# A change to a kernel

A Trainium2 kernel in raw Bass. Each change is traced through the code before it is run; then its result is given, and at the end why.

## The inputs

The reference program's inputs, by name, type and shape:

~~~text
x: float32 [128, 128, 256]
adj: int32 [128, 128, 128]
L0_gnn_weight: float32 [3, 256, 256]
L0_gnn_w_ih: float32 [768, 256]
L0_gnn_w_hh: float32 [768, 256]
L0_gnn_b_ih: float32 [768]
L0_gnn_b_hh: float32 [768]
L1_gnn_W: float32 [256, 256]
L1_gnn_a: float32 [1, 512]
~~~

## The kernel

This version passes the check below. Parts that the changes do not touch are left out, as marked.

~~~python
from contextlib import ExitStack
import concourse.bass as bass
from concourse import mybir
F32 = mybir.dt.float32
F32R = mybir.dt.float32r
F16 = mybir.dt.float16
I32 = mybir.dt.int32
ALU = mybir.AluOpType
ACT = mybir.ActivationFunctionType
AX_X = mybir.AxisListType.X
P = 128
D = 256
KC = D // P
GROUP = 4
T = GROUP * P
LAYERS = 3
GATES = 3 * KC
ALPHA = 0.2
EPS = 1e-5
MASKED = -1e30
HSCALE = 2048.0
PSCALE = 16384.0
STEPS = ("hn0", "r0", "in0", "z0", "hn1", "r1", "in1", "z1")
SIDE = {
# ... lines 25 to 55 left out
    (3, 7): [("attend", 0, 1, -1)],
    (4, 0): [("update", 1, 1, 1, 0), ("scores", 1, -1)],
    (4, 1): [("transpose", 1, 2, 0, 0)],
    (4, 2): [("split_state", 1, 2, 0, 0), ("softmax", 1, -1)],
    (4, 3): [("transpose", 1, 2, 1, 0), ("stats_gnn", 0, 1)],
    (4, 4): [("update", 0, 2, 0, 0), ("neighbours", 1, 2, 0, 0)],
    (4, 5): [("probs_transpose", 1, -1), ("split_state", 1, 2, 1, 0), ("apply_gnn", 0, 1)],
    (4, 6): [("neighbours", 1, 2, 1, 0), ("split_gnn", 0, 1)],
    (4, 7): [("gather", 1, 0, -1)],
    (5, 0): [("residual", 0, 0, 0), ("update", 0, 2, 1, 0)],
    (5, 1): [("first_transpose", 0, 0, 1), ("gather", 1, 1, -1)],
    (5, 2): [("attend", 1, 0, -1), ("neighbours", 0, 0, 0, 1), ("stats_gnn", 1, 1)],
    (5, 3): [("residual", 0, 1, 0), ("attend", 1, 1, -1)],
    (5, 4): [("first_transpose", 0, 1, 1), ("update", 1, 2, 0, 0)],
    (5, 5): [("neighbours", 0, 0, 1, 1), ("stats_att", 0, 0)],
    (5, 6): [("apply_gnn", 1, 1)],
    (5, 7): [("split_gnn", 1, 1), ("apply_att", 0, 0)],
}
SETUP_SIDE = {
    9: [("stats_gnn", 0)],
    17: [("stats_gnn", 1), ("apply_gnn", 0), ("split_gnn", 0)],
    21: [("first_transpose", 0, 0)],
    22: [("neighbours", 0, 0)],
    23: [("first_transpose", 0, 1)],
    24: [("neighbours", 0, 1)],
}
HEAD = [("apply_gnn", 1), ("split_gnn", 1)]
LAST_SLOT_SIDE = {
    (5, 0): [("residual", 0, 0, 0), ("update", 0, 2, 1, 0)],
    (5, 1): [("gather", 1, 1, -1), ("attend", 1, 0, -1)],
    (5, 2): [("residual", 0, 1, 0), ("stats_att", 0, 0)],
    (5, 3): [("attend", 1, 1, -1)],
    (5, 4): [("update", 1, 2, 0, 0), ("apply_att", 0, 0)],
    (5, 5): [("split_att", 0, 0), ("dots", 0, 0, 0)],
    (5, 6): [("dots", 0, 1, 0)],
    (5, 7): [("scores", 0, 0)],
}
TAIL = [("update", 1, 2, 1), ("residual", 1, 0), ("softmax", 0), ("residual", 1, 1), ("stats_att", 1),
        ("probs_transpose", 0), ("gather", 0, 0), ("gather", 0, 1), ("apply_att", 1), ("attend", 0, 0),
        ("split_att", 1), ("dots", 1, 0), ("dots", 1, 1), ("scores", 1), ("softmax", 1),
        ("attend", 0, 1), ("probs_transpose", 1), ("gather", 1, 0), ("gather", 1, 1), ("attend", 1, 0),
        ("attend", 1, 1)]
def per_group(p, a):
    return p * 2 + a + 1
def per_chunk(p, a, c):
    return p * 4 + 2 * a + c + 1
def per_graph(p, a, b):
    return p * 8 + 4 * a + b + 1
def per_gate(p, a, layer, c):
    return p * 12 + 4 * layer + 2 * a + c + 1
def per_later_layer(p, a, layer, c):
    return p * 8 + 4 * (layer - 1) + 2 * a + c + 1
def per_load(p):
    return p * 16 + 16
def wait_reached(engine, semaphore, count):
    if not (isinstance(count, int) and count < 1):
        engine.wait_ge(semaphore, count)
def graph_blocks(nc, x, adj, weight, w_ih, w_hh, b_ih, b_hh, att_w, att_a, out):
    graphs = x.shape[0]
    pairs = graphs // (2 * GROUP)
    assert x.shape[1:] == (P, D) and weight.shape[0] == LAYERS and graphs == pairs * 2 * GROUP
    ctx = ExitStack()
    with ctx:
        def sb(name, shape, dtype):
            return ctx.enter_context(nc.sbuf_tensor(name, shape, dtype))
        def sem(name):
            return ctx.enter_context(nc.semaphore(name))
        ident = sb("ident", [P, P], F32)
        wi_hi = sb("wi_hi", [P, LAYERS, KC, 3 * D], F32R)
        wi_lo = sb("wi_lo", [P, LAYERS, KC, 3 * D], F32R)
        wh_hi = sb("wh_hi", [P, KC, 3 * D], F32R)
        wh_lo = sb("wh_lo", [P, KC, 3 * D], F32R)
        wa_hi = sb("wa_hi", [P, KC, D], F32R)
        wa_lo = sb("wa_lo", [P, KC, D], F32R)
        c12 = sb("c12", [P, 2, D], F32)
        bih = sb("bih", [P, GATES], F32)
        bhh = sb("bhh", [P, GATES], F32)
        b_rz = sb("b_rz", [P, 4], F32)
# ... lines 134 to 136 left out
        def both(name, shape, dtype):
            return [sb(f"{name}{a}", shape, dtype) for a in range(2)]
# ... lines 139 to 149 left out
        def bank(name):
            return ctx.enter_context(nc.psum_tensor(name, [P, 512], F32))
        nb_bank, t_bank = bank("nb_bank"), bank("t_bank")
        KINDS = ("gnn", "att")
# ... lines 154 to 162 left out
        LN_STEPS = 10
# ... lines 164 to 170 left out
        def dram_group(view, index):
            return view[bass.ds(index, 1)].rearrange("n t b d -> (n t) b d")
        def exists(p):
            return not isinstance(p, int) or 0 <= p < pairs
        def load_gnn(sp, p, a):
            index = sp.snap(p * 2 + a)
            wait_reached(sp, relu_gnn_ready, per_group(p - 1, a))
            sp.dma_start(x_in[a][:], dram_group(x_v, index)).then_inc(x_in_loaded[a], 16)
            wait_reached(sp, adj_s_ready, per_group(p - 1, a))
            sp.dma_start(adj_in[a][:], dram_group(adj_v, index)).then_inc(adj_in_loaded[a], 16)
        def statistics(kind, source):
            for b in range(GROUP):
                last = nc.vector.bn_stats(stats[kind][:, b, :], source[:, b, :])
            last.then_inc(stats_ready[kind], 1)
        def stats_gnn(dve, p, a):
            dve.wait_ge(x_in_loaded[a], per_load(p))
            wait_reached(dve, ln_step["gnn"], (per_group(p, a) - 1) * LN_STEPS)
            statistics("gnn", x_in[a])
            dve.wait_ge(adj_in_loaded[a], per_load(p))
            wait_reached(dve, nb_done, per_gate(p - 1, a, 2, 1))
            nc.vector.tensor_scalar(adj_s[a][:], adj_in[a][:], 0.0, 1.0 / HSCALE, ALU.not_equal,
                                    ALU.mult).then_inc(adj_s_ready, 1)
        def split_gnn(dve, p, a):
            dve.wait_ge(first_h_hi_ready, per_group(p, a))
            for c in range(KC):
                last = nc.vector.scalar_tensor_tensor(h_lo[a][:, c], relu_gnn[:, :, c * P:(c + 1) * P], HSCALE,
                                                      h_hi[a][:, c], ALU.mult, ALU.subtract)
            last.then_inc(first_h_lo_ready, 1)
        def norm(kind, source, target, ready):
            rstd, shift = ln[kind][7], ln[kind][9]
            for b in range(GROUP):
                last = nc.scalar.activation(target[:, b, :], source[:, b, :], ACT.Relu,
                                            bias=shift[:, b:b + 1], scale=rstd[:, b:b + 1])
            last.then_inc(ready, 1)
        def apply_gnn(act, p, a):
            wait_reached(act, first_t_done, per_chunk(p, a, 0) - 1)
            wait_reached(act, first_h_lo_ready, per_group(p, a) - 1)
            act.wait_ge(ln_step["gnn"], per_group(p, a) * LN_STEPS)
            norm("gnn", x_in[a], relu_gnn, relu_gnn_ready)
            wait_reached(act, nb_done, per_gate(p - 1, a, 2, 1))
            act.wait_ge(relu_gnn_ready, per_group(p, a))
            for c in range(KC):
                last = nc.scalar.activation(h_hi[a][:, c], relu_gnn[:, :, c * P:(c + 1) * P], ACT.Copy,
                                            scale=HSCALE)
            last.then_inc(first_h_hi_ready, 1)
# ... lines 216 to 240 left out
        def products(bank_ap, terms, start=True, stop=True):
            todo = [m for w_hi, w_lo, d_hi, d_lo in terms for m in ((w_hi, d_hi), (w_hi, d_lo), (w_lo, d_hi))]
            for i, (w, d) in enumerate(todo):
                last = nc.tensor.matmul(bank_ap, w, d, start=start and i == 0,
                                        stop=stop and i == len(todo) - 1)
            return last
        def group_transposes(source, blocks, target=t_bank):
            for b in range(GROUP):
                last = nc.tensor.transpose(target[:, b * P:(b + 1) * P], blocks(source, b), ident[:])
            return last
        def first_transpose_pe(pe, p, a, c):
            pe.wait_ge(relu_gnn_ready, per_group(p, a))
            wait_reached(pe, first_ht_lo_ready, per_chunk(p, a, c) - 1)
            wait_reached(pe, x1_ready, per_chunk(p - 1, a, c))
            group_transposes(relu_gnn, lambda s, b: s[:, b, c * P:(c + 1) * P]).then_inc(first_t_done, 1)
        def neighbours_pe(pe, p, a, layer, c):
# ... lines 257 to 263 left out
            for b in range(GROUP):
                block_ap = nb_bank[:, b * P:(b + 1) * P]
                nc.tensor.matmul(block_ap, h_hi[a][:, c, b, :], adj_s[a][:, b, :], start=True, stop=False)
                last = nc.tensor.matmul(block_ap, h_lo[a][:, c, b, :], adj_s[a][:, b, :],
                                        start=False, stop=True)
            last.then_inc(nb_done, 1)
        def first_transpose_act(act, p, a, c):
            act.wait_ge(first_t_done, per_chunk(p, a, c))
            nc.scalar.activation(ht[a][:, c, :], t_bank[:], ACT.Copy)
            nc.scalar.activation(ht_hi[0][a][:, c, :], t_bank[:], ACT.Copy).then_inc(first_ht_hi_ready, 1)
        def neighbours_act(act, p, a, layer, c):
            act.wait_ge(nb_done, per_gate(p, a, layer, c))
            nc.scalar.activation(nb_hi[a][:, c, :], nb_bank[:], ACT.Copy).then_inc(nb_hi_ready, 1)
        def low_part(lo, whole, hi, ready):
            nc.vector.tensor_tensor(lo, whole, hi.bitcast(F32), ALU.subtract).then_inc(ready, 1)
        def first_transpose_dve(dve, p, a, c):
            dve.wait_ge(first_ht_hi_ready, per_chunk(p, a, c))
            low_part(ht_lo[0][a][:, c, :], t_bank[:], ht_hi[0][a][:, c, :], first_ht_lo_ready)
        def neighbours_dve(dve, p, a, layer, c):
            dve.wait_ge(nb_hi_ready, per_gate(p, a, layer, c))
            low_part(nb_lo[a][:, c, :], nb_bank[:], nb_hi[a][:, c, :], nb_lo_ready)
        with ExitStack() as setup:
            def tmp(name, shape, dtype=F32):
                return setup.enter_context(nc.sbuf_tensor(name, shape, dtype))
            raw_ih = tmp("raw_ih", [P, GATES, D])
            raw_hh = tmp("raw_hh", [P, GATES, D])
            raw_w = tmp("raw_w", [P, LAYERS, KC, D])
            raw_att = tmp("raw_att", [P, KC, D])
            att_col = tmp("att_col", [P, 2, KC])
            ih_hi = tmp("ih_hi", [P, KC, 3 * D], F32R)
            ih_lo = tmp("ih_lo", [P, KC, 3 * D], F32R)
            w_hi = tmp("w_hi", [P, LAYERS, KC, D], F32R)
            w_lo = tmp("w_lo", [P, LAYERS, KC, D], F32R)
            banks = [setup.enter_context(nc.psum_tensor(f"setup_bank{i}", [P, 512], F32)) for i in range(4)]
            LOADS = ("ih", "w", "hh", "att", "col", "bih", "bhh")
            loaded = {what: setup.enter_context(nc.semaphore(f"{what}_loaded")) for what in LOADS}
            ident_ready = setup.enter_context(nc.semaphore("ident_ready"))
            bank_full = setup.enter_context(nc.semaphore("bank_full"))
            hi_ready = setup.enter_context(nc.semaphore("hi_ready"))
            bank_read = setup.enter_context(nc.semaphore("bank_read"))
            bias_step = setup.enter_context(nc.semaphore("bias_step"))
            COLS = (slice(0, 2 * D), slice(2 * D, 3 * D))
            HALF = (slice(0, 3 * P), slice(3 * P, 6 * P))
            fills = [("ih", k, half) for k in range(KC) for half in range(2)]
            fills += [("w", (layer, k), 0) for layer in range(LAYERS) for k in range(KC)]
            transposed = len(fills)
            fills += [("wi", (0, k), part) for k in range(KC) for part in range(2)]
            fills += [("hh", k, part) for k in range(KC) for part in range(2)]
            fills += [("wi", (1, k), part) for k in range(KC) for part in range(2)]
            fills += [("att", k, 0) for k in range(KC)] + [("col", 0, 0)]
            fills += [("wi", (2, k), part) for k in range(KC) for part in range(2)]
            def setup_order(fill, side):
                for n, (what, where, which) in enumerate(fills):
                    fill(n, what, where, which)
                    for stage, *group in SETUP_SIDE.get(n, ()):
                        if stage in side:
                            side[stage](0, *group)
            def split_target(what, where, which):
                if what == "ih":
                    return ih_hi[:, where, HALF[which]], ih_lo[:, where, HALF[which]], 1.0
                if what == "w":
                    layer, e = where
                    return w_hi[:, layer, e, :], w_lo[:, layer, e, :], 1.0
                if what == "hh":
                    return wh_hi[:, where, COLS[which]], wh_lo[:, where, COLS[which]], (0.5 if which else 1.0)
                if what == "att":
                    return wa_hi[:, where, :], wa_lo[:, where, :], 1.0
                if what == "col":
                    return c12[:, 0, :], c12[:, 1, :], 1.0
                layer, k = where
                return wi_hi[:, layer, k, COLS[which]], wi_lo[:, layer, k, COLS[which]], 1.0
            with nc.Block() as block:
                @block.sync
                def _(sp):
                    sp.dma_start(raw_ih[:], w_ih.rearrange("(c p) e -> p c e", p=P)).then_inc(loaded["ih"], 16)
                    sp.dma_start(raw_w[:], weight.rearrange("l (c p) e -> p l c e", p=P)).then_inc(loaded["w"], 16)
                    load_gnn(sp, 0, 0)
                    sp.dma_start(raw_hh[:], w_hh.rearrange("(c p) e -> p c e", p=P)).then_inc(loaded["hh"], 16)
                    load_gnn(sp, 0, 1)
                    sp.dma_start(raw_att[:], att_w.rearrange("(c p) f -> p c f", p=P)).then_inc(loaded["att"], 16)
                    with nc.allow_non_contiguous_dma(reason="small vectors, once"):
                        sp.dma_start(att_col[:], att_a.rearrange("o (w k p) -> p (o w) k", w=2, p=P)).then_inc(loaded["col"], 16)
                        sp.dma_start(bih[:], b_ih.rearrange("(c p) -> p c", p=P)).then_inc(loaded["bih"], 16)
                        sp.dma_start(bhh[:], b_hh.rearrange("(c p) -> p c", p=P)).then_inc(loaded["bhh"], 16)
                @block.gpsimd
                def _(pool):
                    nc.gpsimd.memset(ident[:], 0.0).then_inc(ident_ready, 1)
                    nc.gpsimd.memset(quarter, 0.25)
                    nc.gpsimd.memset(per_d, 1.0 / D)
                    nc.gpsimd.memset(eps, EPS)
                    nc.gpsimd.memset(minus_half, -0.5).then_inc(ident_ready, 1)
                    pool.wait_ge(ident_ready, 2)
                    nc.gpsimd.affine_select(out=ident[:], in_=ident[:], compare_op=ALU.not_equal, fill=1.0, base=0,
                                            pattern=[[-1, P]], channel_multiplier=1).then_inc(ident_ready, 1)
                    setup_order(lambda *fill: None, {
                        "stats_gnn": lambda p, a: norm_factors(pool, "gnn", p, a, relu_gnn_ready)})
                @block.tensor
                def _(pe):
                    def fill(n, what, where, which):
                        bank = banks[n % 4]
                        if what != "wi":
                            pe.wait_ge(loaded[what], 16)
                        if n >= 4:
                            pe.wait_ge(bank_read, n - 3)
                        if what == "ih":
                            for j in range(3):
                                last = nc.tensor.transpose(bank[:, j * P:(j + 1) * P],
                                                           raw_ih[:, 3 * which + j, where * P:(where + 1) * P], ident[:])
                        elif what == "w":
                            layer, e = where
                            for j in range(KC):
                                last = nc.tensor.transpose(bank[:, j * P:(j + 1) * P],
                                                           raw_w[:, layer, j, e * P:(e + 1) * P], ident[:])
                        elif what == "hh":
                            for j in range(4 if which == 0 else 2):
                                last = nc.tensor.transpose(bank[:, j * P:(j + 1) * P],
                                                           raw_hh[:, 4 * which + j, where * P:(where + 1) * P], ident[:])
                        elif what == "att":
                            for j in range(KC):
                                last = nc.tensor.transpose(bank[:, j * P:(j + 1) * P],
                                                           raw_att[:, j, where * P:(where + 1) * P], ident[:])
                        elif what == "col":
                            for i in range(2):
                                for j in range(KC):
                                    last = nc.tensor.matmul(bank[:, i * D:(i + 1) * D],
                                                            att_col[:, i, j:j + 1].broadcast_to([P, P]),
                                                            raw_att[:, j, :], start=(j == 0), stop=(j == KC - 1))
                        else:
                            layer, k = where
                            cols = COLS[which]
                            pe.wait_ge(bank_read, transposed)
                            last = products(bank[:, 0:cols.stop - cols.start],
                                            [(w_hi[:, layer, e, k * P:(k + 1) * P], w_lo[:, layer, e, k * P:(k + 1) * P],
                                              ih_hi[:, e, cols], ih_lo[:, e, cols]) for e in range(KC)])
                        last.then_inc(bank_full, 1)
                    pe.wait_ge(ident_ready, 3)
                    setup_order(fill, {"first_transpose": lambda *which: first_transpose_pe(pe, *which),
                                       "neighbours": lambda p, a, c: neighbours_pe(pe, p, a, 0, c)})
                @block.scalar
                def _(act):
                    def fill(n, *which):
                        hi, _, scale = split_target(*which)
                        act.wait_ge(bank_full, n + 1)
                        nc.scalar.activation(hi, banks[n % 4][:, 0:hi.shape[-1]], ACT.Copy,
                                             scale=scale).then_inc(hi_ready, 1)
                    setup_order(fill, {"apply_gnn": lambda p, a: apply_gnn(act, p, a),
                                       "first_transpose": lambda *which: first_transpose_act(act, *which),
                                       "neighbours": lambda p, a, c: neighbours_act(act, p, a, 0, c)})
                @block.vector
                def _(dve):
                    def fill(n, *which):
                        hi, lo, scale = split_target(*which)
                        dve.wait_ge(hi_ready, n + 1)
                        if which[0] == "col":
                            nc.vector.tensor_copy(lo, banks[n % 4][:, D:2 * D]).then_inc(bank_read, 1)
                            return
                        nc.vector.scalar_tensor_tensor(lo, banks[n % 4][:, 0:lo.shape[-1]], scale, hi.bitcast(F32),
                                                       ALU.mult, ALU.subtract).then_inc(bank_read, 1)
                    setup_order(fill, {"stats_gnn": lambda p, a: stats_gnn(dve, p, a),
                                       "split_gnn": lambda p, a: split_gnn(dve, p, a),
                                       "first_transpose": lambda *which: first_transpose_dve(dve, *which),
                                       "neighbours": lambda p, a, c: neighbours_dve(dve, p, a, 0, c)})
                    for what in ("bih", "bhh"):
                        dve.wait_ge(loaded[what], 16)
                    nc.vector.tensor_tensor(b_rz[:], bih[:, 0:4], bhh[:, 0:4], ALU.add).then_inc(bias_step, 1)
                    dve.wait_ge(bias_step, 1)
                    nc.vector.tensor_scalar(b_rz[:], b_rz[:], 0.5, None, ALU.mult)
                    nc.vector.tensor_scalar(b_hn[:], bhh[:, 4:6], 0.5, None, ALU.mult)
        x_res = both("x_res", [P, GROUP, D], F32)
        adj_att = both("adj_att", [P, GROUP, P], I32)
# ... lines 434 to 438 left out
        dot_terms = sb("dot_terms", [P, GROUP, 2, D], F32)
        vt_hi = sb("vt_hi", [P, KC, T], F32R)
        vt_lo = sb("vt_lo", [P, KC, T], F32R)
        hn_b = [sb(f"hn_b{c}", [P, T], F32) for c in range(2)]
        tanh_r = [sb(f"tanh_r{c}", [P, T], F32) for c in range(2)]
        tanh_z = [sb(f"tanh_z{c}", [P, T], F32) for c in range(2)]
        n_pre = [sb(f"n_pre{c}", [P, T], F32) for c in range(2)]
        n_out = [sb(f"n_out{c}", [P, T], F32) for c in range(2)]
        diff = [sb(f"diff{c}", [P, T], F32) for c in range(2)]
        score = sb("score", [P, GROUP, P], F32)
        prob = sb("prob", [P, GROUP, P], F32)
        pt_hi = sb("pt_hi", [P, GROUP, P], F16)
        pt_lo = sb("pt_lo", [P, GROUP, P], F16)
        row_max = sb("row_max", [P, GROUP], F32)
        minus_max = sb("minus_max", [P, GROUP], F32)
        row_sum = sb("row_sum", [P, GROUP], F32)
        row_inv = sb("row_inv", [P, GROUP], F32)
        hn_bank, r_bank, in_bank, z_bank = bank("hn_bank"), bank("r_bank"), bank("in_bank"), bank("z_bank")
        w_bank, s_bank = bank("w_bank"), bank("s_bank")
        def after_gates(p):
            return isinstance(p, int) and p == pairs - 1
        def gather_bank(p, half):
            return r_bank if after_gates(p) and half == 1 else s_bank
        def attend_bank(p, half):
            return (z_bank, nb_bank)[half] if after_gates(p) else w_bank
        x_res_loaded = [sem(f"x_res_loaded{a}") for a in range(2)]
        adj_att_loaded = [sem(f"adj_att_loaded{a}") for a in range(2)]
        out_stored = [sem(f"out_stored{a}") for a in range(2)]
        hn_done, r_done, in_done, z_done = sem("hn_done"), sem("r_done"), sem("in_done"), sem("z_done")
        t_done, res_t_done = sem("t_done"), sem("res_t_done")
        gather_done, s2_done, probs_t_done, attend_done = (sem("gather_done"), sem("s2_done"), sem("probs_t_done"),
                                                       sem("attend_done"))
        hn_ready, tanh_r_ready, n_ready, tanh_z_ready = (sem("hn_ready"), sem("tanh_r_ready"), sem("n_ready"),
                                                         sem("tanh_z_ready"))
        ht_hi_ready = sem("ht_hi_ready")
        h_hi_ready = sem("h_hi_ready")
        relu_att_ready = sem("relu_att_ready")
        u_hi_ready, vt_hi_ready, prob_ready, pt_hi_ready = (sem("u_hi_ready"), sem("vt_hi_ready"),
                                                             sem("prob_ready"), sem("pt_hi_ready"))
        rn_ready, n_pre_ready, diff_ready, zdiff_ready, h_ready = (sem("rn_ready"), sem("n_pre_ready"),
                                                                   sem("diff_ready"), sem("zdiff_ready"),
                                                                   sem("h_ready"))
        ht_lo_ready = sem("ht_lo_ready")
        u_lo_ready, vt_lo_ready, pt_lo_ready = sem("u_lo_ready"), sem("vt_lo_ready"), sem("pt_lo_ready")
        dots_ready = sem("dots_ready")
        mask_ready, sum_ready, leaky_ready, masked_ready, max_ready, minus_max_ready = (
# ... lines 485 to 487 left out
        def slots(p, gate, side):
            for slot in range(2 * LAYERS):
                for step in range(len(STEPS)):
                    gate(p, slot % 2, slot // 2, STEPS[step][:-1], step // 4)
                    last_slot = slot == 2 * LAYERS - 1 and not exists(p + 1)
                    for stage, *which, offset in (LAST_SLOT_SIDE if last_slot else SIDE).get((slot, step), ()):
                        if stage in side and exists(p + offset):
                            side[stage](p + offset, *which)
        def all_pairs(engine, gate, side):
            for stage, *which in HEAD:
                if stage in side:
                    side[stage](0, *which)
            slots(0, gate, side)
            with engine.Fori(1, pairs - 1) as p:
                slots(p, gate, side)
            slots(pairs - 1, gate, side)
            for stage, *which in TAIL:
                if stage in side:
                    side[stage](pairs - 1, *which)
        with nc.Block() as block:
            @block.sync
            def _(sp):
                def store(p, a):
                    index = sp.snap(p * 2 + a)
                    sp.wait_ge(out_ready, per_chunk(p, a, 1))
                    sp.dma_start(dram_group(out_v, index), x_res[a][:]).then_inc(out_stored[a], 16)
                def load_att(p, a):
                    index = sp.snap(p * 2 + a)
                    wait_reached(sp, out_stored[a], per_load(p - 1))
                    sp.dma_start(x_res[a][:], dram_group(x_v, index)).then_inc(x_res_loaded[a], 16)
                    wait_reached(sp, mask_ready, per_group(p - 1, a))
                    sp.dma_start(adj_att[a][:], dram_group(adj_v, index)).then_inc(adj_att_loaded[a], 16)
                def pair(p):
                    for a in range(2):
                        if exists(p + 1):
                            load_gnn(sp, p + 1, a)
                    for a in range(2):
                        if exists(p - 1):
                            store(p - 1, a)
                        load_att(p, a)
                pair(0)
                with sp.Fori(1, pairs - 1) as p:
                    pair(p)
                pair(pairs - 1)
                for a in range(2):
                    store(pairs - 1, a)
                for a in range(2):
                    sp.wait_ge(out_stored[a], per_load(pairs - 1))
            @block.tensor
            def _(pe):
                def gate(p, a, layer, name, c):
# ... lines 539 to 545 left out
                    if name == "hn":
                        if c == 0 and layer == 0:
                            pe.wait_ge(first_ht_lo_ready, per_chunk(p, a, 1))
                        elif c == 0:
                            pe.wait_ge(ht_lo_ready, per_later_layer(p, a, layer, 1))
                        wait_reached(pe, hn_ready, n - 1)
                        products(hn_bank[:], from_h).then_inc(hn_done, 1)
                    elif name == "r":
                        wait_reached(pe, tanh_r_ready, n - 1)
                        products(r_bank[:], from_h, stop=False)
                        if c == 0:
                            pe.wait_ge(nb_lo_ready, per_gate(p, a, layer, 1))
                        products(r_bank[:], from_nb, start=False).then_inc(r_done, 1)
                    elif name == "in":
                        wait_reached(pe, n_pre_ready, n - 1)
                        products(in_bank[:], from_nb).then_inc(in_done, 1)
                    else:
                        wait_reached(pe, tanh_z_ready, n - 1)
                        products(z_bank[:], from_h + from_nb).then_inc(z_done, 1)
                def columns_of(source, b):
                    return source[:, b * P:(b + 1) * P]
                def transpose(p, a, layer, c):
                    pe.wait_ge(h_ready, per_gate(p, a, layer - 1, c))
                    wait_reached(pe, h_lo_ready, per_later_layer(p, a, layer, c) - 1)
                    if layer == 1 and a == 0 and c == 0:
                        pe.wait_ge(first_ht_lo_ready, per_chunk(p, 1, 1))
                    group_transposes(ht[a][:, c, :], columns_of).then_inc(t_done, 1)
                def residual(p, a, c):
                    pe.wait_ge(h_ready, per_gate(p, a, LAYERS - 1, c))
                    wait_reached(pe, x1_ready, per_chunk(p, a, c) - 1)
                    if a == 0 and c == 0:
                        pe.wait_ge(h_lo_ready, per_later_layer(p, 1, 2, 1))
                    if exists(p + 1) and (a, c) != (0, 0):
                        before = (0, 0) if a == 0 else ((0, 1) if c == 0 else (1, 0))
                        pe.wait_ge(first_ht_lo_ready, per_chunk(p + 1, *before))
                    group_transposes(ht[a][:, c, :], columns_of).then_inc(res_t_done, 1)
                def scores(p, a):
                    pe.wait_ge(dots_ready, per_group(p, a))
                    wait_reached(pe, vt_lo_ready, per_chunk(p, a, 0) - 1)
                    for b in range(GROUP):
                        last = nc.tensor.transpose(s_bank[:, b * P:(b + 1) * P],
                                                   s12[a][:, b, 1:2].broadcast_to([P, P]), ident[:])
                    last.then_inc(s2_done, 1)
                def probs_transpose(p, a):
                    pe.wait_ge(prob_ready, per_group(p, a))
                    for b in range(GROUP):
                        last = nc.tensor.transpose(s_bank[:, b * P:(b + 1) * P], prob[:, b, :], ident[:])
                    last.then_inc(probs_t_done, 1)
                def gather(p, a, half):
                    n = per_chunk(p, a, half)
                    pe.wait_ge(u_lo_ready, per_group(p, a))
                    pe.wait_ge(pt_lo_ready, per_group(p, a))
                    if after_gates(p) and half == 1:
                        pe.wait_ge(tanh_r_ready, per_gate(p, 1, LAYERS - 1, 1))
                        if a == 1:
                            pe.wait_ge(vt_lo_ready, n - 2)
                    elif half == 1:
                        pe.wait_ge(vt_lo_ready, n - 1)
                    for k in range(KC):
                        for i in range(2):
                            b = 2 * half + i
                            target = gather_bank(p, half)[:, (2 * k + i) * P:(2 * k + i + 1) * P]
                            cols = slice(k * P, (k + 1) * P)
                            last = products(target, [(u_hi[a][:, b, cols], u_lo[a][:, b, cols],
                                                      pt_hi[:, b, :], pt_lo[:, b, :])])
                    last.then_inc(gather_done, 1)
                def attend(p, a, half):
                    n = per_chunk(p, a, half)
                    pe.wait_ge(vt_lo_ready, n)
                    if after_gates(p) and a == 0:
                        pe.wait_ge(tanh_z_ready, per_gate(p, 1, LAYERS - 1, 1))
                        pe.wait_ge(nb_lo_ready, per_gate(p, 1, LAYERS - 1, 1))
                    else:
                        wait_reached(pe, out_ready, n - 2 if after_gates(p) else n - 1)
                    for i in range(2):
                        nodes = slice((2 * half + i) * P, (2 * half + i + 1) * P)
# ... lines 622 to 629 left out
            def _(act):
                def gate(p, a, layer, name, c):
                    n = per_gate(p, a, layer, c)
                    if name == "hn":
                        act.wait_ge(hn_done, n)
                        wait_reached(act, rn_ready, n - 2)
                        nc.scalar.activation(hn_b[c][:], hn_bank[:], ACT.Identity,
                                             bias=b_hn[:, c:c + 1]).then_inc(hn_ready, 1)
                    elif name == "r":
                        act.wait_ge(r_done, n)
# ... lines 640 to 642 left out
                    elif name == "z":
                        act.wait_ge(n_pre_ready, n)
                        wait_reached(act, h_ready, n - 2)
                        nc.scalar.activation(n_out[c][:], n_pre[c][:], ACT.Tanh,
                                             bias=bih[:, 4 + c:5 + c]).then_inc(n_ready, 1)
                        act.wait_ge(z_done, n)
                        wait_reached(act, zdiff_ready, n - 2)
                        nc.scalar.activation(tanh_z[c][:], z_bank[:], ACT.Tanh, bias=b_rz[:, 2 + c:3 + c],
                                             scale=0.5).then_inc(tanh_z_ready, 1)
                def split_state(p, a, layer, c):
                    act.wait_ge(h_ready, per_gate(p, a, layer - 1, c))
                    nc.scalar.activation(ht_hi[layer % 2][a][:, c, :], ht[a][:, c, :],
                                         ACT.Copy).then_inc(ht_hi_ready, 1)
                def apply_att(p, a):
                    wait_reached(act, u_lo_ready, per_group(p, a) - 1)
                    wait_reached(act, dots_ready, per_group(p, a) - 1)
                    act.wait_ge(ln_step["att"], per_group(p, a) * LN_STEPS)
                    norm("att", x_res[a], relu_att, relu_att_ready)
                def split_att(p, a):
                    wait_reached(act, gather_done, per_chunk(p, 0, 0) - 1)
                    act.wait_ge(relu_att_ready, per_group(p, a))
                    nc.scalar.activation(u_hi[a][:], relu_att[:], ACT.Copy, scale=HSCALE).then_inc(u_hi_ready, 1)
                def transpose(p, a, layer, c):
                    act.wait_ge(t_done, per_later_layer(p, a, layer, c))
                    nc.scalar.activation(h_hi[a][:, c].rearrange("p b t -> p (b t)"), t_bank[:], ACT.Copy,
                                         scale=HSCALE).then_inc(h_hi_ready, 1)
                def softmax(p, a):
                    act.wait_ge(minus_max_ready, per_group(p, a))
                    wait_reached(act, probs_t_done, per_group(p, a) - 1)
                    for b in range(GROUP):
                        last = nc.scalar.activation(prob[:, b, :], score[:, b, :], ACT.Exp,
                                                    bias=minus_max[:, b:b + 1], accum_out=row_sum[:, b:b + 1])
                    last.then_inc(prob_ready, 1)
                def probs_transpose(p, a):
                    act.wait_ge(probs_t_done, per_group(p, a))
                    wait_reached(act, gather_done, per_chunk(p, a, 0) - 1)
                    nc.scalar.activation(pt_hi[:].rearrange("p b t -> p (b t)"), s_bank[:], ACT.Copy,
                                         scale=PSCALE).then_inc(pt_hi_ready, 1)
                def gather(p, a, half):
                    act.wait_ge(gather_done, per_chunk(p, a, half))
                    wait_reached(act, attend_done, per_chunk(p, a, 0) - 1)
                    nc.scalar.activation(vt_hi[:, :, 2 * P * half:2 * P * (half + 1)],
                                         gather_bank(p, half)[:].rearrange("p (k t) -> p k t", k=KC), ACT.Copy,
                                         scale=1.0 / (HSCALE * PSCALE)).then_inc(vt_hi_ready, 1)
# ... lines 687 to 693 left out
            def _(dve):
                def gate(p, a, layer, name, c):
                    n = per_gate(p, a, layer, c)
                    if name == "r":
                        dve.wait_ge(hn_ready, n)
                        dve.wait_ge(tanh_r_ready, n)
                        wait_reached(dve, n_ready, n - 2)
                        nc.vector.scalar_tensor_tensor(n_pre[c][:], tanh_r[c][:], 1.0, hn_b[c][:], ALU.add,
                                                       ALU.mult).then_inc(rn_ready, 1)
                    elif name == "in":
                        dve.wait_ge(rn_ready, n)
                        dve.wait_ge(in_done, n)
                        nc.vector.tensor_tensor(n_pre[c][:], n_pre[c][:], in_bank[:], ALU.add).then_inc(n_pre_ready, 1)
                def update(p, a, layer, c):
                    n = per_gate(p, a, layer, c)
                    dve.wait_ge(n_ready, n)
                    wait_reached(dve, h_ready, n - 2)
                    nc.vector.tensor_tensor(diff[c][:], ht[a][:, c, :], n_out[c][:], ALU.subtract).then_inc(diff_ready, 1)
                    dve.wait_ge(diff_ready, n)
                    dve.wait_ge(tanh_z_ready, n)
                    nc.vector.scalar_tensor_tensor(diff[c][:], tanh_z[c][:], 1.0, diff[c][:], ALU.add,
                                                   ALU.mult).then_inc(zdiff_ready, 1)
                    dve.wait_ge(zdiff_ready, n)
                    nc.vector.scalar_tensor_tensor(ht[a][:, c, :], diff[c][:], 0.5, n_out[c][:], ALU.mult,
                                                   ALU.add).then_inc(h_ready, 1)
                def split_state(p, a, layer, c):
                    q = layer % 2
                    dve.wait_ge(ht_hi_ready, per_later_layer(p, a, layer, c))
                    low_part(ht_lo[q][a][:, c, :], ht[a][:, c, :], ht_hi[q][a][:, c, :], ht_lo_ready)
                def stats_att(p, a):
                    dve.wait_ge(x1_ready, per_chunk(p, a, 1))
                    wait_reached(dve, ln_step["att"], (per_group(p, a) - 1) * LN_STEPS)
                    statistics("att", x_res[a])
                def transpose(p, a, layer, c):
                    dve.wait_ge(h_hi_ready, per_later_layer(p, a, layer, c))
                    nc.vector.scalar_tensor_tensor(h_lo[a][:, c].rearrange("p b t -> p (b t)"), t_bank[:], HSCALE,
                                                   h_hi[a][:, c].rearrange("p b t -> p (b t)"), ALU.mult,
                                                   ALU.subtract).then_inc(h_lo_ready, 1)
                def residual(p, a, c):
                    dve.wait_ge(x_res_loaded[a], per_load(p))
                    dve.wait_ge(res_t_done, per_chunk(p, a, c))
                    part = x_res[a][:, :, c * P:(c + 1) * P]
                    nc.vector.tensor_tensor(part, part, t_bank[:].rearrange("p (b t) -> p b t", b=GROUP),
                                            ALU.add).then_inc(x1_ready, 1)
                def split_att(p, a):
                    dve.wait_ge(u_hi_ready, per_group(p, a))
                    wait_reached(dve, gather_done, per_chunk(p, 0, 0) - 1)
                    nc.vector.scalar_tensor_tensor(u_lo[a][:], relu_att[:], HSCALE, u_hi[a][:], ALU.mult,
                                                   ALU.subtract).then_inc(u_lo_ready, 1)
                def dots(p, a, half):
                    for b in (2 * half, 2 * half + 1):
                        for i in range(2):
                            last = nc.vector.tensor_tensor_reduce(dot_terms[:, b, i, :], relu_att[:, b, :],
                                                                  c12[:, i, :], 1.0, 0.0, ALU.mult, ALU.add,
                                                                  s12[a][:, b, i:i + 1])
                    if half == 1:
                        last.then_inc(dots_ready, 1)
                def scores(p, a):
                    n = per_group(p, a)
                    dve.wait_ge(adj_att_loaded[a], per_load(p))
                    wait_reached(dve, probs_t_done, n - 1)
                    nc.vector.tensor_scalar(prob[:], adj_att[a][:], 0.0, MASKED, ALU.is_equal,
                                            ALU.mult).then_inc(mask_ready, 1)
                    dve.wait_ge(s2_done, n)
                    wait_reached(dve, prob_ready, n - 1)
                    nc.vector.tensor_tensor(score[:], s_bank[:].rearrange("p (b t) -> p b t", b=GROUP),
                                            s12[a][:, :, 0:1].broadcast_to([P, GROUP, P]),
                                            ALU.add).then_inc(sum_ready, 1)
                    dve.wait_ge(sum_ready, n)
                    nc.vector.scalar_tensor_tensor(score[:], score[:], ALPHA, score[:], ALU.mult,
                                                   ALU.max).then_inc(leaky_ready, 1)
                    dve.wait_ge(leaky_ready, n)
                    dve.wait_ge(mask_ready, n)
                    nc.vector.tensor_tensor(score[:], score[:], prob[:], ALU.add).then_inc(masked_ready, 1)
                    dve.wait_ge(masked_ready, n)
                    nc.vector.tensor_reduce(row_max[:], score[:], AX_X, ALU.max).then_inc(max_ready, 1)
                    dve.wait_ge(max_ready, n)
                    nc.vector.tensor_scalar(minus_max[:], row_max[:], -1.0, None, ALU.mult).then_inc(minus_max_ready, 1)
                def probs_transpose(p, a):
                    n = per_group(p, a)
                    dve.wait_ge(prob_ready, n)
                    nc.vector.reciprocal(row_inv[:], row_sum[:]).then_inc(inv_ready, 1)
                    dve.wait_ge(inv_ready, n)
                    nc.vector.scalar_tensor_tensor(row_scale[a][:], row_max[:], 0.5 * MASKED, row_inv[:], ALU.is_gt,
                                                   ALU.mult).then_inc(row_scale_ready, 1)
                    dve.wait_ge(pt_hi_ready, n)
                    nc.vector.scalar_tensor_tensor(pt_lo[:].rearrange("p b t -> p (b t)"), s_bank[:], PSCALE,
                                                   pt_hi[:].rearrange("p b t -> p (b t)"), ALU.mult,
                                                   ALU.subtract).then_inc(pt_lo_ready, 1)
                def gather(p, a, half):
                    dve.wait_ge(vt_hi_ready, per_chunk(p, a, half))
                    part = slice(2 * P * half, 2 * P * (half + 1))
                    nc.vector.scalar_tensor_tensor(vt_lo[:, :, part],
                                                   gather_bank(p, half)[:].rearrange("p (k t) -> p k t", k=KC),
                                                   1.0 / (HSCALE * PSCALE), vt_hi[:, :, part].bitcast(F32),
                                                   ALU.mult, ALU.subtract).then_inc(vt_lo_ready, 1)
                def attend(p, a, half):
                    dve.wait_ge(attend_done, per_chunk(p, a, half))
                    dve.wait_ge(row_scale_ready, per_group(p, a))
                    for i in range(2):
                        b = 2 * half + i
                        last = nc.vector.scalar_tensor_tensor(x_res[a][:, b, :], attend_bank(p, half)[:, i * D:(i + 1) * D],
                                                              row_scale[a][:, b:b + 1], x_res[a][:, b, :], ALU.mult,
                                                              ALU.add)
                    last.then_inc(out_ready, 1)
# ... lines 799 to 807 left out
            def _(pool):
                all_pairs(pool, lambda *step: None, {
                    "stats_gnn": lambda p, a: norm_factors(pool, "gnn", p, a, relu_gnn_ready),
                    "stats_att": lambda p, a: norm_factors(pool, "att", p, a, relu_att_ready)})
_INS = ["x", "adj", "L0_gnn_weight", "L0_gnn_w_ih", "L0_gnn_w_hh", "L0_gnn_b_ih", "L0_gnn_b_hh", "L1_gnn_W",
        "L1_gnn_a"]
def kernel(**inputs):
# ... lines 815 to 820 left out
    for name in _INS:
        a = _np.ascontiguousarray(inputs[name])
        arrays[f"in_{name}_dram"] = a
        args.append(nc.dram_tensor(f"in_{name}_dram", a.shape, _mybir.dt.from_np(a.dtype), kind="ExternalInput").ap())
    out = nc.dram_tensor("out_dram", inputs["x"].shape, _mybir.dt.float32, kind="ExternalOutput").ap()
# ... lines 826 to 829 left out
~~~

## The check

Each version is built for the chip and then run in the instruction-level simulator with its race detector on. The run must end, and the outputs must be finite and agree with the reference within bounds. A version can fail by a data race, a semaphore race, a deadlock, NaN or inf, wrong values, a read of memory that it has not written, or a refusal by the build. The simulator fills memory that was never written with NaN and refuses most reads of bytes that still belong to an earlier tile.

## Change 1, to the kernel above

~~~diff
--- before.py
+++ after.py
@@ -88,13 +88,12 @@
     (5, 4): [("update", 1, 2, 0, 0), ("apply_att", 0, 0)],
     (5, 5): [("split_att", 0, 0), ("dots", 0, 0, 0)],
     (5, 6): [("dots", 0, 1, 0)],
-    (5, 7): [("scores", 0, 0)],
 }
-TAIL = [("update", 1, 2, 1), ("residual", 1, 0), ("softmax", 0), ("residual", 1, 1), ("stats_att", 1),
-        ("probs_transpose", 0), ("gather", 0, 0), ("gather", 0, 1), ("apply_att", 1), ("attend", 0, 0),
-        ("split_att", 1), ("dots", 1, 0), ("dots", 1, 1), ("scores", 1), ("softmax", 1),
-        ("attend", 0, 1), ("probs_transpose", 1), ("gather", 1, 0), ("gather", 1, 1), ("attend", 1, 0),
-        ("attend", 1, 1)]
+TAIL = [("update", 1, 2, 1), ("residual", 1, 0), ("residual", 1, 1), ("stats_att", 1), ("scores", 0),
+        ("apply_att", 1), ("split_att", 1), ("softmax", 0), ("dots", 1, 0), ("dots", 1, 1),
+        ("probs_transpose", 0), ("scores", 1), ("gather", 0, 0), ("gather", 0, 1), ("softmax", 1),
+        ("attend", 0, 0), ("attend", 0, 1), ("probs_transpose", 1), ("gather", 1, 0), ("gather", 1, 1),
+        ("attend", 1, 0), ("attend", 1, 1)]
 def per_group(p, a):
     return p * 2 + a + 1
 def per_chunk(p, a, c):
@@ -295,7 +294,7 @@
             w_hi = tmp("w_hi", [P, LAYERS, KC, D], F32R)
             w_lo = tmp("w_lo", [P, LAYERS, KC, D], F32R)
             banks = [setup.enter_context(nc.psum_tensor(f"setup_bank{i}", [P, 512], F32)) for i in range(4)]
-            LOADS = ("ih", "w", "hh", "att", "col", "bih", "bhh")
+            LOADS = ("ih", "ih_tail", "w", "hh", "att", "col", "bih", "bhh")
             loaded = {what: setup.enter_context(nc.semaphore(f"{what}_loaded")) for what in LOADS}
             ident_ready = setup.enter_context(nc.semaphore("ident_ready"))
             bank_full = setup.enter_context(nc.semaphore("bank_full"))
@@ -304,7 +303,7 @@
             bias_step = setup.enter_context(nc.semaphore("bias_step"))
             COLS = (slice(0, 2 * D), slice(2 * D, 3 * D))
             HALF = (slice(0, 3 * P), slice(3 * P, 6 * P))
-            fills = [("ih", k, half) for k in range(KC) for half in range(2)]
+            fills = [("ih", k, half) for half in range(2) for k in range(KC)]
             fills += [("w", (layer, k), 0) for layer in range(LAYERS) for k in range(KC)]
             transposed = len(fills)
             fills += [("wi", (0, k), part) for k in range(KC) for part in range(2)]
@@ -335,7 +334,10 @@
             with nc.Block() as block:
                 @block.sync
                 def _(sp):
-                    sp.dma_start(raw_ih[:], w_ih.rearrange("(c p) e -> p c e", p=P)).then_inc(loaded["ih"], 16)
+                    ih_v = w_ih.rearrange("(c p) e -> p c e", p=P)
+                    for half in range(2):
+                        sp.dma_start(raw_ih[:, 3 * half:3 * half + 3], ih_v[:, 3 * half:3 * half + 3]).then_inc(
+                            loaded["ih_tail" if half else "ih"], 16)
                     sp.dma_start(raw_w[:], weight.rearrange("l (c p) e -> p l c e", p=P)).then_inc(loaded["w"], 16)
                     load_gnn(sp, 0, 0)
                     sp.dma_start(raw_hh[:], w_hh.rearrange("(c p) e -> p c e", p=P)).then_inc(loaded["hh"], 16)
@@ -362,7 +364,7 @@
                     def fill(n, what, where, which):
                         bank = banks[n % 4]
                         if what != "wi":
-                            pe.wait_ge(loaded[what], 16)
+                            pe.wait_ge(loaded["ih_tail" if what == "ih" and which else what], 16)
                         if n >= 4:
                             pe.wait_ge(bank_read, n - 3)
                         if what == "ih":
~~~

### Trace

1. Hunks in order.
 - `LAST_SLOT_SIDE`: the entry `(5, 7): [("scores", 0, 0)]` goes, so `scores(p,0)` of the last pair leaves the last slot.
 - `TAIL`: reordered, with `scores 0` added after `stats_att 1`. It touches `s_bank`, `t_bank`, `prob`, `score`, `relu_att`, `u_hi/u_lo`, `pt_hi/pt_lo`, `vt_hi/vt_lo` and their semaphores.
 - `LOADS`: gains `"ih_tail"`, one more setup semaphore.
 - `fills`: the four "ih" entries become half-major.
 - Sync block: the load of `raw_ih` becomes two DMAs of three row blocks each.
 - Tensor `fill`: the awaited name becomes `ih_tail` for which = 1.

2. Split load: does each transpose wait for its own bytes? Half 0 writes `raw_ih[:, 0:3]` and adds 16 to `loaded["ih"]`; half 1 writes `raw_ih[:, 3:6]` and adds 16 to `loaded["ih_tail"]`. The PE reads `raw_ih[:, 3 * which + j, ...]` for j = 0..2: blocks 0-2 for which = 0, blocks 3-5 for which = 1. The new wait selects the matching name. Each semaphore has one DMA, so 16 means that this DMA has landed; the Trainium skill's DMA page warns against two in-flight DMAs sharing one, and these do not. Source and destination are both [128, 3, 256]. Closed by `loaded["ih_tail" if what == "ih" and which else what]`.

3. Fill order: the list is now (ih,0,0), (ih,1,0), (ih,0,1), (ih,1,1), for n = 0..3. PE, ACT and DVE all iterate the same `fills`, and `split_target` uses `where` and `which`, so `ih_hi[:, where, HALF[which]]` gets the same data as before. `transposed` stays 4 + 6 = 10. The "wi" fills wait `bank_read >= 10`, hence for all four ih splits. The indices in `SETUP_SIDE` (9, 17, 21 to 24) keep their meaning, since the length is unchanged. Closed.

4. Removed slot entry: does anything between (5,7) and the new place need `scores(p,0)`? The tail runs `update 1 2 1`, both residuals and `stats_att 1` first. Their waits are `n_ready`, `h_ready`, `x1_ready`, `res_t_done`, `x_res_loaded` and the like; none names `s2_done`, `mask_ready`, `minus_max_ready` or `prob_ready`. A missing key is handled by `.get(..., ())`. Nothing depended on the earlier place.

5. Counts at the start of the tail, with p = pairs - 1. Each pair adds four to `gather_done` and `vt_lo_ready` (a = 0,1, half = 0,1), and two to `probs_t_done`, `prob_ready`, `s2_done` and `dots_ready`. Pair p-1's gathers run through offset -1 in slots 4 and 5, the last being `("gather", 1, 1, -1)` at (5,1). Pair p's gathers appear only in `TAIL`. So `vt_lo_ready` is at most 4p until the tail's first gather. `dots_ready` gets 2p+1 from `("dots", 0, 1, 0)` at (5,6).

6. `scores(p,0)` on PE: `pe.wait_ge(dots_ready, per_group(p, a))` asks 2p+1, reached. `wait_reached(pe, vt_lo_ready, per_chunk(p, a, 0) - 1)` asks 4p+1-1 = 4p, reached. DVE writes the mask into `prob` after `probs_t_done >= 2p`, reached by pair p-1. It proceeds through `s2_done` 2p+1 to `minus_max_ready` 2p+1.

7. `apply_att 1`, `split_att 1`, `softmax 0`: does the single `relu_att` get overwritten too early, or ACT stall? ACT waits `u_lo_ready >= 2p+1`, which `split_att(p,0)` at (5,5) gives, and `dots_ready >= 2p+1`. Both old readers of `relu_att` are therefore finished. `ln_step["att"]` comes from `norm_factors`, whose body is left out; its inputs arrive from `stats_att 1`, which DVE issues earlier. `split_att 1` asks `gather_done >= per_chunk(p,0,0) - 1` = 4p, reached, and writes `u_hi[1]`, not the buffer of a = 0. `softmax 0` asks `minus_max_ready` 2p+1 and `probs_t_done` 2p, both available, and raises `prob_ready` to 2p+1. This part moves.

8. `dots 1 0`, `dots 1 1`: on DVE they follow `split_att 1`, which waited for `u_hi_ready`, itself behind `relu_att_ready` 2p+2. They raise `dots_ready` to 2p+2. `probs_transpose 0` on PE waits `prob_ready` 2p+1, fills `s_bank` and raises `probs_t_done` to 2p+1. ACT asks `gather_done >= 4p` and copies to `pt_hi`; DVE then writes `pt_lo`, using `row_sum` and `row_max` before `scores 1` rewrites anything. No stall here.

9. `scores 1` now stands before `gather 0 0` and `gather 0 1`. Can its PE wait be met? The lines are `pe.wait_ge(dots_ready, per_group(p, a))`, asking 2p+2, reached, and then `wait_reached(pe, vt_lo_ready, per_chunk(p, a, 0) - 1)`. With a = 1, `per_chunk(p,1,0)` = 4p + 2 + 0 + 1 = 4p+3, so the wait asks 4p+2. From step 5 the value is 4p.

10. Who could raise it? Only `gather` on DVE: `low`-part instructions ending `.then_inc(vt_lo_ready, 1)`, behind `dve.wait_ge(vt_hi_ready, per_chunk(p, a, half))`. ACT raises `vt_hi_ready` after `act.wait_ge(gather_done, per_chunk(p, a, half))`, which asks 4p+1 and 4p+2. `gather_done` is raised by the last PE matmul of `gather(p,0,0)` and `gather(p,0,1)`. In PE's tail those stand after `scores 1`. PE's stream is one program with one counter, and a semaphore wait in it holds the instructions written behind it; the reordering that the Trainium skill's TensorE page describes is an LDWEIGHTS pulled ahead of in-flight matmuls, not a gather passing an unmet wait.

11. Does DVE offer another way out? In `scores 1` it writes the mask after `probs_t_done >= 2p+1`, which is met, then stops at `dve.wait_ge(s2_done, n)` with n = 2p+2. That increment is PE's own in `scores 1`. So PE waits for `vt_lo_ready` 4p+2, ACT at `gather 0 0` waits for `gather_done` 4p+1, DVE waits for `s2_done` 2p+2. No increment remains in flight for any of the three. In the old tail both gathers preceded `scores 1`, so the same wait could be met.

12. As an example of the counts, p = 1: PE wants 6, the value is 4, and gathers five and six are queued behind the wait. The count depends on p only as an offset, so the stall does not depend on the value of p.

13. Remaining places: `softmax 1`, the `attend` stages and pair 1's gathers are behind the stall and never run. Sync's final stores wait for `out_ready`, which `attend` on DVE would raise, so they hang as well. `attend` is partly left out, but the stall comes before it.

14. Weighing: the setup split closes, and the earlier tail stages meet their waits and guard `prob`, `relu_att` and `s_bank`. The stall at `scores 1` is certain on every schedule. The forecast is a deadlock in the tail: PE in `scores(p,1)` waiting for `vt_lo_ready` 4p+2, while the gathers that would produce it stand later on the same engine.

Verdict before the run: it deadlocks (chance of passing: 2 in 100).

### Result

The version deadlocked.

~~~text
DeadlockException: Deadlock detected!
simulate(): machine quiescent with 13 timeline(s) still parked — deadlock:
  Core 0: DVE waits for PE, PE waits for DVE.
  The program has branches, so an instruction said to be still to come may never run.
  Core 0: DVE is stuck at I-5394 (EventSemaphore, just before kernel.py:761): s2_done (Sem146) is 31 and must be >= 32. PE I-3144 (Matmult, kernel.py:588) would add 1, but comes 3 instructions after I-3141, where PE is stuck.
  Core 0: PE is stuck at I-3141 (Matmult, kernel.py:588): vt_lo_ready (Sem167) is 60 and must be >= 62. DVE I-5406 (TensorScalarPtr, kernel.py:788) would add 1, but comes 7 instructions after I-5394, where DVE is stuck; 3 more instructions would add to it.
  Core 0: SP is stuck at I-630 (DMACopy, kernel.py:515): out_ready (Sem178) is 60 and must be >= 62. DVE I-5412 (TensorScalarPtr, kernel.py:797) would add 1, but comes 11 instructions after I-5394, where DVE is stuck; 3 more instructions would add to it.
  Core 0: PL is stuck at I-5741 (EventSemaphore, just after kernel.py:239): barrier_Pool_Activation_PE_DVE_SP_gather (Sem96) is 0 and must be >= 4. SP I-5738 (Drain, just after kernel.py:515) wou
~~~

## Trying a fix

Steps 9 to 11 found this fault. The message fits p = 15: PE in `scores(p,1)` sees `vt_lo_ready` 60 and needs 4p+2 = 62, DVE sees `s2_done` 31 and needs 2p+2 = 32. The repair puts both gathers of a = 0 before `scores 1`.

~~~diff
--- before.py
+++ after.py
@@ -92,5 +92,5 @@
 TAIL = [("update", 1, 2, 1), ("residual", 1, 0), ("residual", 1, 1), ("stats_att", 1), ("scores", 0),
         ("apply_att", 1), ("split_att", 1), ("softmax", 0), ("dots", 1, 0), ("dots", 1, 1),
-        ("probs_transpose", 0), ("scores", 1), ("gather", 0, 0), ("gather", 0, 1), ("softmax", 1),
+        ("probs_transpose", 0), ("gather", 0, 0), ("gather", 0, 1), ("scores", 1), ("softmax", 1),
         ("attend", 0, 0), ("attend", 0, 1), ("probs_transpose", 1), ("gather", 1, 0), ("gather", 1, 1),
         ("attend", 1, 0), ("attend", 1, 1)]
~~~

The gathers need only `u_lo_ready` and `pt_lo_ready` 2p+1, so they raise `vt_lo_ready` to 4p+2 before `scores 1` reuses `s_bank`. After it, `softmax 1`, both attends of a = 0 and `probs_transpose 1` find their counts. No count or space is added. The remaining risk is a race that the stall hid in the later tail or in omitted lines; the printed guards for `prob`, `row_max`, `pt_hi` and `vt_hi` hold, so a pass is likely. Chance of passing: 94 in 100.

The patched version passed the check.

The patched version passed, which bears out the cause; it was not run on a chip. The patch cures the fault. It gives up the early place of `scores 1`, whose `s_bank` transposes again follow both gathers of a = 0. "The gathers need only `u_lo_ready` and `pt_lo_ready` 2p+1" is false: `gather 0 1` also waits for `tanh_r_ready` 12p+12, a count of the finished gates.

## Why change 1 failed

The deciding rule comes from the code and the message: a wait cannot be met by increments that depend on instructions issued behind it on the same engine. In the passing kernel the same wait was met because both gathers of a = 0 preceded `scores 1` in `TAIL`.

A chip should hang too: the Trainium skill's hang page names unsatisfiable semaphore waits as a cause of hangs. Not run there.

The trace in hindsight. The verdict before the run was right, and steps 9 to 11 decided it. The pass of the patched version, in which only the place of `scores 1` among the tail stages differs, agrees.

Step 5 is false in "through offset -1 in slots 4 and 5": the printed slots 4 and 5 hold only `gather` of group 1, at (4, 7) and (5, 1). Group 0's must come earlier, in left-out lines, since `attend` of (0, 1) already stands at (3, 7). The count 4p is unharmed.

Step 8 is false in "writes `pt_lo`, using `row_sum` and `row_max`": `pt_lo` is formed from `s_bank` and `pt_hi`, while `row_sum` and `row_max` go into `row_inv` and `row_scale`, which the same stage writes first. Its finding of no stall stands.

Step 13's "pair 1's gathers" holds only for the p = 1 of step 12: in the run the last pair is 15, and all four of its gathers stand behind the stall, group 0's included.

ACT's place in step 11 rests partly on left-out lines; the printed message does not show it.

To carry over. When stages of a hand-ordered schedule move, recount the semaphore waits of every stage that moved or was passed, following each producer chain back to the same engine, because a wait, such as the one that frees a shared bank, can end up ahead of its own producer.
